# A change to a kernel

A Trainium2 kernel in raw Bass. Each change is traced through the code before it is run; then its result is given, and at the end why.

## The inputs

From the reference program:

~~~python
kernel_name = 'mk_gnn_ffn_d2_gnn_r32_12fd2e'
~~~

The reference program's inputs, by name, type and shape:

~~~text
x: float32 [3125, 256]
src: int32 [50000]
dst: int32 [50000]
L0_gnn_W1: float32 [256, 256]
L0_gnn_b1: float32 [256]
L0_gnn_W2: float32 [256, 256]
L0_gnn_b2: float32 [256]
L0_ffn_W_fx: float32 [256, 512]
L0_ffn_b_fx: float32 [512]
L0_ffn_W_x: float32 [256, 512]
L0_ffn_b_x: float32 [512]
L0_ffn_W_slice: float32 [64, 64]
L0_ffn_b_slice: float32 [64]
L0_ffn_W_q: float32 [64, 64]
L0_ffn_W_k: float32 [64, 64]
L0_ffn_W_v: float32 [64, 64]
L0_ffn_W_out: float32 [512, 256]
L0_ffn_b_out: float32 [256]
L0_ffn_temperature: float32 [1, 8, 1, 1]
L1_gnn_Wq: float32 [256, 256]
L1_gnn_bq: float32 [256]
L1_gnn_Wk: float32 [256, 256]
L1_gnn_bk: float32 [256]
L1_gnn_Wv: float32 [256, 256]
L1_gnn_bv: float32 [256]
L1_gnn_Wp: float32 [256, 256]
L1_gnn_bp: float32 [256]
L1_gnn_ln_g: float32 [256]
L1_gnn_ln_b: float32 [256]
L1_gnn_W1: float32 [1024, 256]
L1_gnn_b1: float32 [1024]
L1_gnn_W2: float32 [256, 1024]
L1_gnn_b2: float32 [256]
L1_ffn_router_w: float32 [32, 256]
L1_ffn_router_b: float32 [32]
L1_ffn_W1: float32 [32, 256, 64]
L1_ffn_b1: float32 [32, 64]
L1_ffn_W2: float32 [32, 64, 256]
L1_ffn_b2: float32 [32, 256]
~~~

## The kernel

This version passes the check below. Parts that the changes do not touch are left out, as marked.

~~~python
from contextlib import ExitStack
import numpy as np
import concourse.bass as bass
from concourse import mybir
F32 = mybir.dt.float32
BF16 = mybir.dt.bfloat16
I32 = mybir.dt.int32
U32 = mybir.dt.uint32
ALU = mybir.AluOpType
ACT = mybir.ActivationFunctionType
AX = mybir.AxisListType.X
P = 128
NODES = 3125
EDGES = 50000
C = 256
KC = C // P
TILES = -(-NODES // P)
ROWS = TILES * P
# ... lines 19 to 24 stand in the diff
STEP_TABLE = STEP_GROUPS * P
ADD_LAG = 6
SPREAD_LAG = 2
PAD_DST = ROWS
U = 4
SUMW = C + 1
H0, D0, G0 = 8, 64, 64
INNER = H0 * D0
H1, D1 = 8, 32
ACCW = C + H1
# ... lines 35 to 38 left out
EPS = 1e-5
def early(t, n):
    return isinstance(t, int) and t < n
def late(t, count, n):
    return isinstance(t, int) and t >= count - n
# ... lines 44 to 51 stand in the diff
            body(i - lag, (v - lag) % unroll)
    head = -(-(depth + unroll) // unroll)
    last = count // unroll
    for i in range(head * unroll):
        turn(i, i % unroll)
    with eng.Fori(head, last) as g:
        for v in range(unroll):
            turn(g * unroll + v, v)
    for i in range(last * unroll, count + depth):
        turn(i, i % unroll)
def landed(t, slot, unroll):
    return (t - slot) * (16 // unroll) + 16
class Chain:
    def __init__(self, eng, sem, start, length):
        self.eng, self.sem, self.start, self.length, self.n = eng, sem, start, length, 0
    def __call__(self, ins):
        ins.then_inc(self.sem, 1)
        self.n += 1
        assert self.n <= self.length
        self.eng.wait_ge(self.sem, self.start + self.n)
def chain(eng, sem, length, at=0):
    return lambda t: Chain(eng, sem, length * t + at, length)
WEIGHTS = ["l0_w1t", "l0_w2t", "l0_fx", "l0_slice_out", "l1_qt", "l1_kvt", "l1_pt", "l1_w1t", "l1_w2t",
# ... lines 75 to 88 stand in the diff
            return ctx.enter_context(nc.semaphore(name))
        def sb(name, shape, dt=F32):
            return ctx.enter_context(nc.sbuf_tensor(name, shape, dt))
# ... lines 92 to 98 left out
        wt_rows = wt_dram.rearrange("t p n -> p t n")
        out_rows = out.rearrange("(t p) c -> p t c", p=P)
        s_fence = sem("fence")
        def carry_waits(eng):
            eng.sem_inc(s_fence, 1)
        def fence(eng, signal, value):
            eng.wait_ge(signal, value)
            carry_waits(eng)
        bank = [ctx.enter_context(nc.psum_tensor(f"bank{i}", [P, 512], F32)) for i in range(8)]
        x = sb("x", [P, TILES, C])
        acc = sb("acc", [P, TILES * ACCW])
        q_tab = sb("q_tab", [P, TILES * C])
        ident = sb("ident", [P, P])
# ... lines 112 to 117 left out
        acc_off = sb("acc_off", [1, STEP_TABLE + STEP_UNROLL], I32)
        q_off = sb("q_off", [1, STEP_TABLE + STEP_UNROLL], I32)
        w = {name: sb("w_" + name, list(a[name].shape)) for name in WEIGHTS}
        bias = {name: sb("b_" + name, [P, a[name].shape[1]]) for name in BIASES}
        slice_out = sb("slice_out", [P, INNER // P, C])
        b1_mlp = sb("b1_mlp", [P, MC])
        w_logits = sb("w_logits", [P, KC, INNER])
# ... lines 125 to 150 stand in the diff
        s_dchain, s_pchain = sem("table_chain_dve"), sem("table_chain_pool")
        s_below, s_bound = sem("chunk_ends_compared"), sem("tile_ends_counted")
# ... lines 153 to 156 left out
        with ExitStack() as scope:
            def sc(name, shape, dt=F32):
                return scope.enter_context(nc.sbuf_tensor(name, shape, dt))
# ... lines 160 to 175 left out
            def _(sp):
# ... lines 177 to 180 left out
                for name in BIASES:
                    sp.dma_start(bias[name][:], a[name].broadcast_to((P, a[name].shape[1]))).then_inc(s_w, 16)
# ... lines 183 to 209 left out
            def _(dve):
# ... lines 211 to 227 left out
                for j in range(JR):
                    link(dve.tensor_scalar(passed[:], bound[:], step_no[:, j:j + 1], None, ALU.is_lt))
                    link(dve.tensor_reduce(step_tile[:, j:j + 1], passed[:], AX, ALU.add))
                    dve.tensor_tensor(step_chunk[:, j:j + 1], step_no[:, j:j + 1], step_tile[:, j:j + 1],
                                      ALU.subtract).then_inc(s_chunk, 1)
                link(dve.tensor_scalar(tile_row0[:], step_tile[:], float(P), None, ALU.mult))
                dve.wait_ge(s_gathered, 16 * JR)
                for j in range(JR):
                    dve.tensor_copy(edges_f[:, j, 0:P], edges_i[:, j, 0:P]).then_inc(s_rel, 1)
                    dve.tensor_scalar(edges_f[:, j, P:2 * P], edges_i[:, j, P:2 * P], tile_row0[:, j:j + 1], None,
                                      ALU.subtract).then_inc(s_rel, 1)
# ... lines 239 to 241 left out
                dve.tensor_scalar(acc_off[:, ADD_LAG:ADD_LAG + STEP_TABLE], bank[3][0:1, :], float(ACCW), None, ALU.mult).then_inc(s_tab, 1)
                dve.tensor_scalar(q_off[:, SPREAD_LAG:SPREAD_LAG + STEP_TABLE], bank[3][0:1, :], float(C), None, ALU.mult).then_inc(s_tab, 1)
                dve.wait_ge(s_tab, 4)
            @block.tensor
            def _(pe):
# ... lines 247 to 251 left out
                for j in range(JR):
                    cols = slice(j * P, (j + 1) * P)
                    pe.wait_ge(s_rel, 2 * j + 2)
# ... lines 255 to 261 stand in the diff
        s_mm, s_added = sem("a_product_ready"), sem("a_added")
        s_nchain, s_addchain = sem("a_norm_chain"), sem("a_add_chain")
        s_kept, s_zeroed = sem("a_xn_kept"), sem("a_mean_tables_zeroed")
        with ExitStack() as scope:
            def sc(name, shape, dt=F32):
                return scope.enter_context(nc.sbuf_tensor(name, shape, dt))
            xn = sc("a_xn", [P, 2, C])
            xnt = sc("a_xnt", [P, 2, C])
# ... lines 270 to 277 left out
            def _(sp):
                sp.dma_start(w_xt[:], a["w_xt"]).then_inc(s_wx, 16)
                sp.dma_start(b_x[:], a["b_x"]).then_inc(s_wx, 16)
                for table in sums_dram:
                    sp.dma_start(table.rearrange("(t p) w -> p t w", p=P),
                                 q_tab[:, 0:SUMW].unsqueeze(1).broadcast_to((P, TILES + 1, SUMW))).then_inc(s_zeroed, 16)
                sp.wait_ge(s_zeroed, 16 * U)
# ... lines 285 to 288 left out
            def _(dve):
# ... lines 290 to 293 left out
                for h in range(H0):
                    dve.tensor_scalar(bx_cols[:, h, :], ones[0:D0, :], b_x[:, h:h + 1], None, ALU.mult).then_inc(s_bcol, 1)
                dve.wait_ge(s_fold_mm, 1)
                scale = inv_temp[:].unsqueeze(2).broadcast_to((P, H0, G0))
                for k in range(KC):
                    dve.tensor_tensor(w_logits[:, k, :].rearrange(per_head, h=H0), bank[k][:].rearrange(per_head, h=H0),
                                      scale, ALU.mult).then_inc(s_fold, 1)
                link(dve.tensor_tensor(b_logits[:].rearrange(per_head, h=H0), bank[2][:].rearrange(per_head, h=H0),
                                       bias["b_slice"][:].unsqueeze(1).broadcast_to((P, H0, G0)), ALU.add))
                dve.tensor_tensor(b_logits[:].rearrange(per_head, h=H0), b_logits[:].rearrange(per_head, h=H0),
                                  scale, ALU.mult).then_inc(s_fold, 1)
                dve.tensor_tensor(b1_mlp[:], bank[3][:, 0:MC], w["l1_b1"][:], ALU.add).then_inc(s_fold, 1)
                for k in range(KC):
                    dve.tensor_scalar(w["l1_w1t"][:, k, :], w["l1_w1t"][:, k, :], w["ln_g"][:, k:k + 1], None,
# ... lines 308 to 326 stand in the diff
                def copy(t, u):
                    act.wait_ge(s_xt, t + 1)
                    if not early(t, 2):
                        act.wait_ge(s_mm, t - 1)
                    act.copy(xnt[:, u, :], bank[4 + u][:, 0:C]).then_inc(s_xtc, 1)
# ... lines 332 to 338 stand in the diff
                pe.wait_ge(s_wx, 32)
                pe.wait_ge(s_bcol, H0)
                for h in range(H0):
                    cols = slice(h * G0, (h + 1) * G0)
                    for k in range(KC):
# ... lines 344 to 350 left out
                def turn_rows(t, u):
                    pe.wait_ge(s_xn, t + 1)
                    if not early(t, 2):
                        pe.wait_ge(s_xtc, t - 1)
# ... lines 355 to 357 left out
                def product(t, u):
                    pe.wait_ge(s_xtc, t + 1)
                    if not early(t, 2):
                        pe.wait_ge(s_added, t - 1)
                    for k in range(KC):
# ... lines 363 to 369 stand in the diff
        s_max, s_target = sem("m_duplicates_found"), sem("m_target_ready")
        s_spread, s_spreadc = sem("m_spread_ready"), sem("m_spread_copied")
        s_sum, s_total = sem("m_sum_ready"), sem("m_total_copied")
        s_seg = [sem(f"m_first_ends_landed{u}") for u in range(2)]
        s_add = [sem(f"m_rows_added{u}") for u in range(U)]
        with ExitStack() as scope:
            def sc(name, shape, dt=F32):
                return scope.enter_context(nc.sbuf_tensor(name, shape, dt))
# ... lines 378 to 397 left out
            def _(act):
                def copy_spread(s, u):
                    act.wait_ge(s_spread, s + 1)
                    if not early(s, U):
                        act.wait_ge(s_sum, s - (U - 1))
                    act.copy(spread[:, u % U, :], bank[u % 2][:, 0:P]).then_inc(s_spreadc, 1)
# ... lines 404 to 410 left out
            def _(pool):
# ... lines 412 to 416 left out
                def add(s, u):
# ... lines 418 to 425 left out
                for u in range(U):
                    pool.wait_ge(s_add[u], 16 * (STEPS_RUN // U))
            @block.vector
            def _(dve):
# ... lines 430 to 432 left out
                dve.tensor_scalar(to_spare[:], src_step[:], -1.0, spare[:], ALU.mult, ALU.add).then_inc(s_const, 1)
                dve.wait_ge(s_const, 5)
                def find_earlier(s, u):
                    if u % E == 0:
                        dve.wait_ge(s_seg[u // E], landed(s, u, G))
                    dve.scalar_tensor_tensor(out=earlier[:, u % 2, :], in0=first_row[:, u, :], scalar=src_step[:, bass.ds(s, 1)],
                                             in1=before[:], op0=ALU.is_equal, op1=ALU.mult).then_inc(s_dup, 1)
# ... lines 440 to 444 left out
                def any_earlier(s, u):
                    dve.wait_ge(s_dup, s + 1)
                    dve.tensor_reduce(dup[:, u % E:u % E + 1], earlier[:, u % 2, :], AX, ALU.max).then_inc(s_max, 1)
# ... lines 448 to 450 left out
                def choose(s, u):
                    dve.wait_ge(s_max, s + 1)
                    if not early(s, E):
                        dve.wait_ge(s_add[u % U], landed(s, u % U, U) - 16)
                    dve.scalar_tensor_tensor(out=target[:, u:u + 1], in0=dup[:, u % E:u % E + 1],
                                             scalar=to_spare[:, bass.ds(s, 1)], in1=src_step[:, bass.ds(s, 1)],
                                             op0=ALU.mult, op1=ALU.add).then_inc(s_target, 1)
                pipeline(dve, STEPS_RUN, G, [(2, find_earlier), (2, make_onehot), (2, any_earlier), (2, compare),
# ... lines 459 to 469 stand in the diff
                    if not early(s, 2):
                        pe.wait_ge(s_spreadc, s - 1)
                    pe.matmul(bank[u % 2][:, 0:P], onehot[:, u % E, :], equal[:, u % E, :], start=True, stop=True).then_inc(s_spread, 1)
                def sum_rows(s, u):
                    pe.wait_ge(s_spreadc, s + 1)
                    if not early(s, 2):
                        pe.wait_ge(s_total, s - 1)
# ... lines 477 to 503 stand in the diff
            def _(sp):
                def load(t, u):
# ... lines 506 to 517 stand in the diff
            def _(pool):
                pool.memset(wsum[:], 0.0).then_inc(s_init, 1)
                pool.wait_ge(s_init, 1)
                def sum_weights(t, u):
                    if not early(t, 1):
# ... lines 523 to 555 stand in the diff
                    dve.tensor_tensor(soft[:, u, :, :], soft[:, u, :, :],
                                      hmax[:].unsqueeze(2).broadcast_to((P, H0, G0)), ALU.subtract).then_inc(s_shift, 1)
                def weigh(t, u):
                    dve.wait_ge(s_exp, t + 1)
                    link = Chain(dve, s_c3, 3 * t, 3)
                    link(dve.tensor_reduce(hsum[:], soft[:, u, :, :], AX, ALU.add))
                    link(dve.reciprocal(hsum[:], hsum[:]))
# ... lines 563 to 576 stand in the diff
                def copy_xnt(t, u):
# ... lines 578 to 590 stand in the diff
                    pe.wait_ge(s_wgt, t + 1)
                    for m in range(INNER // P):
                        mm = pe.matmul(bank[5 + m // 2][:, (m % 2) * C:(m % 2 + 1) * C], soft_flat[:, u, m * P:(m + 1) * P],
                                       xn[:, u, :], start=(early(t, 1) and m % 2 == 0), stop=False, skip_group_check=True)
                    mm.then_inc(s_u, 1)
                    if not early(t, 1):
                        pe.wait_ge(s_wtc, t)
                    for m in range(INNER // P):
                        mm = pe.transpose(bank[7][:, m * P:(m + 1) * P], soft_flat[:, u, m * P:(m + 1) * P], ident[:])
                    mm.then_inc(s_wt, 1)
                def logits(t, u):
                    pe.wait_ge(s_xtc, t + 1)
# ... lines 603 to 617 stand in the diff
                    pe.wait_ge(s_xn, t + 1)
                    if not early(t, 1):
                        pe.wait_ge(s_xtc, t)
                    for k in range(KC):
                        mm = pe.transpose(bank[2][:, k * P:(k + 1) * P], xn[:, u, k * P:(k + 1) * P], ident[:])
                    mm.then_inc(s_xt, 1)
                def turn_mean(t, u):
                    pe.wait_ge(s_mean, t + 1)
# ... lines 626 to 634 stand in the diff
            def sc(name, shape, dt=F32):
                return scope.enter_context(nc.sbuf_tensor(name, shape, dt))
            MI = INNER // P
            un = q_tab[:, 0:MI * C].rearrange("p (m c) -> p m c", m=MI)
            norm = sc("c_norm", [P, MI])
# ... lines 640 to 661 left out
            def _(dve):
                count = [0]
                def link(ins):
                    ins.then_inc(s_cv, 1)
                    count[0] += 1
                    dve.wait_ge(s_cv, count[0])
# ... lines 668 to 751 left out
            def _(sp):
                sp.wait_ge(s_cv, C_LAST)
                pairs = attended.rearrange("p (m two) c -> p two m c", two=2)
# ... lines 755 to 764 stand in the diff
            def sc(name, shape, dt=F32):
                return scope.enter_context(nc.sbuf_tensor(name, shape, dt))
            wt = sc("d_wt", [P, 2, INNER])
            xn, xnt = sc("d_xn", [P, 2, C]), sc("d_xnt", [P, 2, C])
# ... lines 769 to 771 left out
            def _(sp):
                def load(t, u):
                    if not early(t, 2):
                        sp.wait_ge(s_o, t - 1)
                    sp.dma_start(wt[:, u:u + 1, :], wt_rows[:, bass.ds(t, 1), :]).then_inc(s_load[u], 16)
                pipeline(sp, TILES, 2, [(0, load)])
# ... lines 778 to 784 stand in the diff
                def keep(t, u):
                    dve.wait_ge(s_qkv, t + 1)
                    dve.tensor_tensor(q_tab[:, bass.ds(t * C, C)], bank[4 + u][:, 0:C], bias["bq"][:], ALU.add
                                      ).then_inc(s_q, 1)
# ... lines 789 to 804 stand in the diff
                def copy_xnt(t, u):
                    act.wait_ge(s_xt, t + 1)
                    if not early(t, 2):
                        act.wait_ge(s_qkv, t - 1)
                    act.copy(xnt[:, u, :], bank[2 + u][:, 0:C]).then_inc(s_xtc, 1)
# ... lines 810 to 816 stand in the diff
            def _(pe):
                def project(t, u):
                    pe.wait_ge(s_xtc, t + 1)
# ... lines 820 to 824 left out
                    for k in range(KC):
                        mm = pe.matmul(bank[6 + u][:], xnt[:, u, k * P:(k + 1) * P], w["l1_kvt"][:, k, :],
                                       start=(k == 0), stop=(k == KC - 1))
                    mm.then_inc(s_qkv, 1)
# ... lines 829 to 835 stand in the diff
                    mm.then_inc(s_o, 1)
                def turn_xn(t, u):
                    pe.wait_ge(s_xn, t + 1)
                    if not early(t, 2):
                        pe.wait_ge(s_xtc, t - 1)
# ... lines 841 to 847 stand in the diff
        s_land = [sem(f"e_kv_landed{u}") for u in range(E)]
        G = STEP_UNROLL
        with ExitStack() as scope:
            def sc(name, shape, dt=F32):
                return scope.enter_context(nc.sbuf_tensor(name, shape, dt))
# ... lines 853 to 873 left out
            def _(act):
                def exponent(s, u):
# ... lines 876 to 878 left out
                    act.activation(msg[:, u % M, C:ACCW], score[:, u % M, :], ACT.Exp).then_inc(s_exp, 1)
                def copy_onehot_t(s, u):
# ... lines 881 to 883 left out
                    act.copy(onehot_t[:, u % M, :], bank[u % 2][:, 0:P]).then_inc(s_ohc, 1)
                def fetch_index(s, u):
                    if not early(s, E):
                        fence(act, s_land[u % E], landed(s, u % E, E) - 16)
                    act.copy(index[:, u % E:u % E + 1], src_step[:, bass.ds(s, 1)]).then_inc(s_idx, 1)
                pipeline(act, STEPS_RUN, G, [(0, fetch_index), (3, exponent), (1, copy_onehot_t)])
# ... lines 890 to 900 stand in the diff
                    dve.tensor_scalar(onehot[:, u % E, :], iota_row[:], dst_step[:, bass.ds(s, 1)], None,
                                      ALU.is_equal).then_inc(s_oh, 1)
                def product(s, u):
                    dve.wait_ge(s_qe, s + 1)
                    dve.wait_ge(s_land[u % E], landed(s, u % E, E))
                    dve.scalar_tensor_tensor(out=prod[:, u % 2, :], in0=bank[2 + u % 2][:, 0:C], scalar=float(D1) ** -0.5,
                                             in1=kv[:, u % E, 0:C], op0=ALU.mult, op1=ALU.mult).then_inc(s_prod, 1)
# ... lines 908 to 920 left out
                def accumulate(s, u):
# ... lines 922 to 924 left out
                    row = acc[:, bass.ds(offsets[(u + ADD_LAG) % G], ACCW)]
                    dve.tensor_tensor(row, row, bank[4 + u % 2][:, 0:ACCW], ALU.add).then_inc(s_acc, 1)
                pipeline(dve, STEPS_RUN, G, [(3, product), (4, message), (3, scores), (0, make_onehot), (3, clip),
                                             (ADD_LAG, accumulate)], load_offsets)
# ... lines 929 to 938 stand in the diff
                        pe.wait_ge(s_ohc, s - 1)
                    pe.transpose(bank[u % 2][:, 0:P], onehot[:, u % E, :], ident[:]).then_inc(s_oht, 1)
# ... lines 941 to 947 left out
                def sum_messages(s, u):
# ... lines 949 to 951 left out
                    pe.matmul(bank[4 + u % 2][:, 0:ACCW], onehot[:, u % E, :], msg[:, u % M, :], start=True, stop=True
# ... lines 953 to 961 stand in the diff
        s_xn, s_xnt, s_xntc = sem("g_xn_ready"), sem("g_xn_transposed"), sem("g_xnt_copied")
# ... lines 963 to 965 left out
        s_c0, s_c1, s_c3, s_c4, s_c6 = sem("f_attended_chain"), sem("f_y_chain"), sem("f_down_chain"), sem("g_route_chain"), sem("g_out_chain")
        s_n0, s_n1, s_n3 = sem("f_feature_norm_chain"), sem("f_hn_chain"), sem("g_xn_chain")
        s_store = [sem(f"g_rows_stored{u}") for u in range(2)]
        with ExitStack() as scope:
            def sc(name, shape, dt=F32):
                return scope.enter_context(nc.sbuf_tensor(name, shape, dt))
            inv_den = sc("f_inv_den", [P, H1])
            wv, wvt, feat = (sc("f_" + n, [P, 2, C]) for n in ("wv", "wvt", "feat"))
            y = sc("f_y", [P, C])
            hn, hnt = sc("f_hn", [P, 2, C]), sc("f_hnt", [P, 2, C])
# ... lines 976 to 978 left out
            xn, xnt = sc("g_xn", [P, 2, C]), sc("g_xnt", [P, 2, C])
# ... lines 980 to 988 left out
            def _(sp):
                def store(t, u):
                    sp.wait_ge(s_done, t + 1)
                    sp.dma_start(out_rows[:, bass.ds(t, 1), :], res[:, u:u + 1, :]).then_inc(s_store[u], 16)
                pipeline(sp, TILES, 2, [(0, store)])
                for u in range(2):
                    sp.wait_ge(s_store[u], 16 * len(range(u, TILES, 2)))
# ... lines 996 to 999 left out
            def _(dve):
                heads = "p (h d) -> p h d"
                def row_of(t):
                    return x[:, bass.ds(t, 1), :].rearrange("p a c -> p (a c)")
                def attended(t, u):
                    if not early(t, 2):
                        dve.wait_ge(s_wvt, t - 1)
                    link = Chain(dve, s_c0, 2 * t, 2)
                    link(dve.tensor_scalar(inv_den[:], acc[:, bass.ds(t * ACCW + C, H1)], 1e-30, None, ALU.max))
                    link(dve.reciprocal(inv_den[:], inv_den[:]))
# ... lines 1010 to 1016 stand in the diff
                    link = Chain(dve, s_c1, 3 * t, 3)
# ... lines 1018 to 1034 stand in the diff
                        dve.wait_ge(s_pickt, t - 1)
                    link = Chain(dve, s_c4, 5 * t, 5)
                    link(dve.tensor_tensor(logit[:], bank[1][:, C:C + EXPERTS], bias["router_b"][:], ALU.add))
                    link(dve.tensor_reduce(best[:], logit[:], AX, ALU.max))
# ... lines 1039 to 1042 left out
                def finish(t, u):
                    dve.wait_ge(s_eo, t + 1)
                    if not early(t, 2):
                        dve.wait_ge(s_store[u], landed(t, u, 2) - 16)
                    dve.scalar_tensor_tensor(out=res[:, u, :], in0=bank[3][:, 0:C], scalar=0.0, in1=row_of(t),
                                             op0=ALU.max, op1=ALU.add).then_inc(s_done, 1)
# ... lines 1049 to 1054 left out
            def _(act):
                def relu(t, u):
                    for q in range(EQ):
# ... lines 1058 to 1060 left out
                        for i in range(QC):
                            m = q * QC + i
                            ins = act.activation(e_hidden[:, u, m, :], bank[6 + q % 2][:, i * P:(i + 1) * P], ACT.Relu,
                                                 bias=w["moe_b1"][:, m:m + 1])
# ... lines 1065 to 1071 left out
                def copy_xnt(t, u):
# ... lines 1073 to 1076 left out
                def gelu(t, u):
# ... lines 1078 to 1080 left out
                    for m in range(MC):
                        ins = act.activation(hidden[:, u, m, :], bank[4 + m // 4][:, (m % 4) * P:(m % 4 + 1) * P], ACT.Gelu,
                                             bias=b1_mlp[:, m:m + 1])
# ... lines 1084 to 1096 left out
            def _(pe):
# ... lines 1098 to 1143 left out
                def turn_xn(t, u):
# ... lines 1145 to 1230 left out
~~~

## The check

Each version is built for the chip and then run in the instruction-level simulator with its race detector on. The run must end, and the outputs must be finite and agree with the reference within bounds. A version can fail by a data race, a semaphore race, a deadlock, NaN or inf, wrong values, a read of memory that it has not written, or a refusal by the build. The simulator fills memory that was never written with NaN and refuses most reads of bytes that still belong to an earlier tile. The race detector takes semaphore waits and drains, with what follows from them, as order. Queue order serves between TensorE's matmuls and transposes, except in the row-tile case below; on another engine it does not order a compute instruction's write after an earlier compute instruction's read, whatever the distance. It also counts as data races, when nothing orders them, two engines on one PSUM bank and 32-partition quadrant, reads included; two matmuls from different row tiles of one tiling mode into one bank and quadrant; and two Pool instructions in which different Q7 cores both read or both write the same 16 partitions, the cores being counted from each operand's start partition. A wait on an engine's compute instruction covers its earlier compute instructions. Most reads of SBUF or PSUM bytes last written under another tensor's name are refused, padding included.

## Change 1, to the kernel above

~~~diff
--- before.py
+++ after.py
@@ -19,6 +19,7 @@
 CHUNKS = -(-EDGES // P)
 STEPS = CHUNKS + TILES - 1
 STEP_UNROLL = 16
+LOADS = 2
 SLOTS = 8
 STEPS_RUN = -(-STEPS // STEP_UNROLL) * STEP_UNROLL
 STEP_GROUPS = -(-(STEPS_RUN + 1) // P)
@@ -44,8 +45,8 @@
 def pipeline(eng, count, unroll, stages, begin=None):
     depth = max(lag for lag, _ in stages)
     def turn(i, v):
-        if begin is not None and v == 0:
-            begin(i)
+        if begin is not None:
+            begin(i, v)
         for lag, body in stages:
             if isinstance(i, int) and not 0 <= i - lag < count:
                 continue
@@ -75,14 +76,6 @@
            "router_t", "moe_w1", "moe_b1", "moe_w2", "moe_b2", "w_slice", "w_q", "w_k", "w_v", "b_fx_row",
            "l1_b1", "ln_g", "ln_b"]
 BIASES = ["b1", "b2", "b_slice", "b_out", "bq", "bkv", "bp", "b2m", "router_b", "temperature"]
-def layer_norm(dve, carry_waits, link, row, stats, mean_var, rstd, out, stats_ready, rstd_ready, count, out_ready):
-    carry_waits(dve)
-    link(dve.bn_stats(stats, row))
-    carry_waits(dve)
-    dve.bn_aggr(mean_var, stats).then_inc(stats_ready, 1)
-    dve.wait_ge(stats_ready, count)
-    dve.wait_ge(rstd_ready, count)
-    dve.tensor_scalar(out, row, mean_var[:, 0:1], rstd, ALU.subtract, ALU.mult).then_inc(out_ready, 1)
 def build(nc, a, out):
     with ExitStack() as ctx:
         def sem(name):
@@ -125,26 +118,34 @@
         b_logits = sb("b_logits", [P, INNER])
         moe_mask = sb("moe_mask", [EXPERTS, EXPERTS * HID], BF16)
         countdown = sb("countdown", [P, EXPERTS])
-        stats = sb("stats", [P, 3, 6])
-        mean_var = sb("mean_var", [P, 3, 2])
-        rstd = sb("rstd", [P, 3])
+        stats = sb("stats", [P, 3, 2, 6])
+        mean_var = sb("mean_var", [P, 3, 2, 2])
+        rstd = sb("rstd", [P, 3, 2])
         norm_sems = [(sem(f"stats_ready{i}"), sem(f"rstd_ready{i}"), sem(f"var_eps{i}")) for i in range(3)]
         norms_before = [0, 0, 0]
         def normalize_stages(i):
             stats_ready, rstd_ready, pool_chain = norm_sems[i]
             base = norms_before[i]
             norms_before[i] += TILES
-            st, mv, rs = stats[:, i, :], mean_var[:, i, :], rstd[:, i:i + 1]
             def pool_stage(pool):
                 def body(t, u):
+                    rs = rstd[:, i, u % 2:u % 2 + 1]
                     fence(pool, stats_ready, base + t + 1)
-                    pool.tensor_scalar(rs, mv[:, 1:2], EPS, None, ALU.add).then_inc(pool_chain, 1)
+                    pool.tensor_scalar(rs, mean_var[:, i, u % 2, 1:2], EPS, None, ALU.add).then_inc(pool_chain, 1)
                     pool.wait_ge(pool_chain, base + t + 1)
                     pool.tensor_tensor(rs, rs, neg_half[:], ALU.pow).then_inc(rstd_ready, 1)
                 return body
-            def dve_norm(dve, link, row, out, t, out_ready):
-                layer_norm(dve, carry_waits, link, row, st, mv, rs, out, stats_ready, rstd_ready, base + t + 1, out_ready)
-            return pool_stage, dve_norm
+            def measure(dve, link, row, t, u):
+                carry_waits(dve)
+                link(dve.bn_stats(stats[:, i, u % 2, :], row))
+                carry_waits(dve)
+                dve.bn_aggr(mean_var[:, i, u % 2, :], stats[:, i, u % 2, :]).then_inc(stats_ready, 1)
+            def apply(dve, row, out, t, u, out_ready):
+                dve.wait_ge(stats_ready, base + t + 1)
+                dve.wait_ge(rstd_ready, base + t + 1)
+                dve.tensor_scalar(out, row, mean_var[:, i, u % 2, 0:1], rstd[:, i, u % 2:u % 2 + 1], ALU.subtract, ALU.mult
+                                  ).then_inc(out_ready, 1)
+            return pool_stage, measure, apply
         s_x, s_w, s_rows = sem("x_in"), sem("weights_in"), sem("dst_rows_in")
         s_gathered = sem("step_rows_gathered")
         s_const, s_acc0 = sem("constants_ready"), sem("acc_zeroed")
@@ -255,7 +256,7 @@
                     pe.transpose(bank[1][:, cols], edges_f[:, j, 0:P], ident[:]).then_inc(s_tr, 1)
                     pe.transpose(bank[2][:, cols], edges_f[:, j, P:2 * P], ident[:]).then_inc(s_tr, 1)
                     pe.transpose(bank[3][0:1, cols], step_tile[:, j:j + 1], ident[:]).then_inc(s_tr, 1)
-        pool_norm, dve_norm = normalize_stages(0)
+        pool_norm, measure, apply = normalize_stages(0)
         s_fold_mm, s_fold, s_bcol = sem("fold_products"), sem("folded"), sem("bias_columns")
         s_fchain = sem("fold_chain")
         s_xn, s_xt, s_xtc = sem("a_xn_ready"), sem("a_xn_transposed"), sem("a_xnt_copied")
@@ -308,19 +309,21 @@
                                       ALU.mult).then_inc(s_fold, 1)
                 link(dve.tensor_tensor(bias["b1"][:], bias["b1"][:], bias["b2"][:], ALU.add))
                 dve.wait_ge(s_fold, 2 * KC + 2)
-                def norm(t, u):
+                def row_of(t):
+                    return x[:, bass.ds(t, 1), :].rearrange("p a c -> p (a c)")
+                def normalize(t, u):
                     if not early(t, 2):
                         dve.wait_ge(s_xt, t - 1)
                         dve.wait_ge(s_kept, t - 1)
-                    link = Chain(dve, s_nchain, t, 1)
-                    dve_norm(dve, link, x[:, bass.ds(t, 1), :].rearrange("p a c -> p (a c)"), xn[:, u, :], t, s_xn)
+                    apply(dve, row_of(t), xn[:, u, :], t, u, s_xn)
                 def add(t, u):
                     dve.wait_ge(s_mm, t + 1)
                     row = x[:, bass.ds(t, 1), :].rearrange("p a c -> p (a c)")
                     link = Chain(dve, s_addchain, t, 1)
                     link(dve.tensor_tensor(row, row, bank[6 + u][:, 0:C], ALU.add))
                     dve.tensor_tensor(row, row, bias["b1"][:], ALU.add).then_inc(s_added, 1)
-                pipeline(dve, TILES, 2, [(0, norm), (1, add)])
+                pipeline(dve, TILES, 2, [(0, lambda t, u: measure(dve, Chain(dve, s_nchain, t, 1), row_of(t), t, u)),
+                                         (1, normalize), (3, add)])
                 dve.wait_ge(s_added, TILES)
             @block.scalar
             def _(act):
@@ -332,7 +335,7 @@
                 def keep(t, u):
                     act.wait_ge(s_xn, t + 1)
                     act.copy(acc[:, bass.ds(t * ACCW, C)], xn[:, u, :]).then_inc(s_kept, 1)
-                pipeline(act, TILES, 2, [(0, keep), (0, copy)])
+                pipeline(act, TILES, 2, [(1, keep), (1, copy)])
                 act.wait_ge(s_kept, TILES)
             @block.tensor
             def _(pe):
@@ -363,7 +366,7 @@
                         mm = pe.matmul(bank[6 + u][:, 0:C], xnt[:, u, k * P:(k + 1) * P], w["l0_w1t"][:, k, :],
                                        start=(k == 0), stop=(k == KC - 1))
                     mm.then_inc(s_mm, 1)
-                pipeline(pe, TILES, 2, [(0, turn_rows), (1, product)])
+                pipeline(pe, TILES, 2, [(1, turn_rows), (2, product)])
         E = SLOTS
         G = STEP_UNROLL
         s_oh, s_eq, s_dup, s_const = sem("m_onehot_ready"), sem("m_equal_ready"), sem("m_earlier_ready"), sem("m_constants_ready")
@@ -459,11 +462,12 @@
                                              (5, choose)])
             @block.tensor
             def _(pe):
-                offsets = []
-                def load_offsets(i):
-                    offsets[:] = nc.values_load_multi_w_load_instructions(
-                        acc_off[0:1, bass.ds(i, G)], engines=(mybir.EngineType.PE,), min_val=0,
-                        max_val=(TILES - 1) * ACCW)[1]
+                offsets = [None] * G
+                def load_offsets(i, v):
+                    if v % LOADS == 0:
+                        offsets[v:v + LOADS] = nc.values_load_multi_w_load_instructions(
+                            acc_off[0:1, bass.ds(i, LOADS)], engines=(mybir.EngineType.PE,), min_val=0,
+                            max_val=(TILES - 1) * ACCW)[1]
                 def count_ends(s, u):
                     pe.wait_ge(s_oh, s + 1)
                     pe.wait_ge(s_eq, s + 1)
@@ -477,27 +481,28 @@
                     pe.matmul(bank[2 + u % 2][:, 0:SUMW], spread[:, u % U, :],
                               acc[:, bass.ds(offsets[(u + ADD_LAG) % G], SUMW)], start=True, stop=True).then_inc(s_sum, 1)
                 pipeline(pe, STEPS_RUN, G, [(ADD_LAG, sum_rows), (4, count_ends)], load_offsets)
-        pool_norm, dve_norm = normalize_stages(0)
+        pool_norm, measure, apply = normalize_stages(0)
         s_mean, s_meant, s_meantc = sem("b_mean_ready"), sem("b_mean_transposed"), sem("b_meant_copied")
         s_mm2 = sem("b_product_ready")
         s_xn, s_xt, s_xtc = sem("b_xn_ready"), sem("b_xn_transposed"), sem("b_xnt_copied")
         s_log, s_shift, s_exp, s_wgt = sem("b_logits_ready"), sem("b_shifted"), sem("b_exp_ready"), sem("b_weights_ready")
         s_wsum, s_u, s_wt, s_wtc = sem("b_weights_summed"), sem("b_sliced"), sem("b_weights_transposed"), sem("b_wt_copied")
         s_c0, s_c1, s_c2, s_c3 = sem("b_mean_chain"), sem("b_norm_chain"), sem("b_shift_chain"), sem("b_weigh_chain")
-        s_init = sem("b_zeroed")
+        s_init, s_added = sem("b_zeroed"), sem("b_added")
         s_store = [sem(f"b_wt_stored{u}") for u in range(2)]
         s_load = [sem(f"b_sums_landed{u}") for u in range(2)]
         wsum = sb("wsum", [P, INNER])
         with ExitStack() as scope:
             def sc(name, shape, dt=F32):
                 return scope.enter_context(nc.sbuf_tensor(name, shape, dt))
-            mean, meant = sc("b_mean", [P, 2, C]), sc("b_meant", [P, 2, C])
-            xn, xnt = sc("b_xn", [P, 2, C]), sc("b_xnt", [P, 2, C])
-            soft = sc("b_soft", [P, 2, H0, G0])
-            soft_flat = soft[:].rearrange("p u h g -> p u (h g)")
+            mean, meant, xnt = sc("b_mean", [P, 2, C]), sc("b_meant", [P, 2, C]), sc("b_xnt", [P, 2, C])
             cnt, hmax, hsum = sc("b_cnt", [P, 1]), sc("b_hmax", [P, H0]), sc("b_hsum", [P, H0])
             wt = sc("b_wt", [P, 2, INNER])
-            sums = q_tab[:, 0:2 * U * SUMW].rearrange("p (u k w) -> p u k w", u=2, k=U)
+            n_sums, n_xn = 2 * U * SUMW, 4 * C
+            sums = q_tab[:, 0:n_sums].rearrange("p (u k w) -> p u k w", u=2, k=U)
+            xn = q_tab[:, n_sums:n_sums + n_xn].rearrange("p (u c) -> p u c", u=4)
+            soft_flat = q_tab[:, n_sums + n_xn:n_sums + n_xn + 4 * INNER].rearrange("p (u n) -> p u n", u=4)
+            soft = soft_flat.rearrange("p u (h g) -> p u h g", h=H0)
             sums_of = sc("b_sums_of", [P, SUMW])
             block = scope.enter_context(nc.Block())
             @block.sync
@@ -506,12 +511,12 @@
                     if not early(t, 2):
                         sp.wait_ge(s_mean, t - 1)
                     for i, table in enumerate(sums_dram):
-                        sp.dma_start(sums[:, u, i, :], table.rearrange("(t p) w -> p t w", p=P)[:, bass.ds(t, 1), :]
-                                     ).then_inc(s_load[u], 16)
+                        sp.dma_start(sums[:, u % 2, i, :], table.rearrange("(t p) w -> p t w", p=P)[:, bass.ds(t, 1), :]
+                                     ).then_inc(s_load[u % 2], 16)
                 def store(t, u):
                     sp.wait_ge(s_wtc, t + 1)
-                    sp.dma_start(wt_rows[:, bass.ds(t, 1), :], wt[:, u:u + 1, :]).then_inc(s_store[u], 16)
-                pipeline(sp, TILES, 2, [(0, load), (4, store)])
+                    sp.dma_start(wt_rows[:, bass.ds(t, 1), :], wt[:, u % 2:u % 2 + 1, :]).then_inc(s_store[u % 2], 16)
+                pipeline(sp, TILES, 4, [(0, load), (6, store)])
                 for u in range(2):
                     sp.wait_ge(s_store[u], 16 * len(range(u, TILES, 2)))
             @block.gpsimd
@@ -523,33 +528,38 @@
                         pool.wait_ge(s_wsum, t)
                     fence(pool, s_wgt, t + 1)
                     pool.tensor_tensor(wsum[:], wsum[:], soft_flat[:, u, :], ALU.add).then_inc(s_wsum, 1)
-                pipeline(pool, TILES, 2, [(3, sum_weights), (1, pool_norm(pool))])
+                pipeline(pool, TILES, 4, [(6, sum_weights), (2, pool_norm(pool))])
                 pool.wait_ge(s_wsum, TILES)
             @block.vector
             def _(dve):
                 def node_mean(t, u):
                     if not early(t, 2):
                         dve.wait_ge(s_meant, t - 1)
-                    dve.wait_ge(s_load[u], U * landed(t, u, 2))
+                    dve.wait_ge(s_load[u % 2], U * landed(t, u % 2, 2))
+                    if not early(t, 1):
+                        dve.wait_ge(s_mean, t)
                     link = Chain(dve, s_c0, 3 * t, 3)
-                    link(dve.tensor_reduce(sums_of[:], sums[:, u, :, :].rearrange("p k w -> p w k"), AX, ALU.add))
+                    link(dve.tensor_reduce(sums_of[:], sums[:, u % 2, :, :].rearrange("p k w -> p w k"), AX, ALU.add))
                     link(dve.tensor_scalar(cnt[:], sums_of[:, C:SUMW], 1.0, None, ALU.max))
                     link(dve.reciprocal(cnt[:], cnt[:]))
-                    dve.tensor_scalar(mean[:, u, :], sums_of[:, 0:C], cnt[:], None, ALU.mult
+                    dve.tensor_scalar(mean[:, u % 2, :], sums_of[:, 0:C], cnt[:], None, ALU.mult
                                       ).then_inc(s_mean, 1)
-                def add_and_norm(t, u):
+                def row_of(t):
+                    return x[:, bass.ds(t, 1), :].rearrange("p a c -> p (a c)")
+                def add_and_measure(t, u):
                     dve.wait_ge(s_mm2, t + 1)
-                    if not early(t, 2):
-                        dve.wait_ge(s_u, t - 1)
-                    link = Chain(dve, s_c1, 2 * t, 2)
-                    row = x[:, bass.ds(t, 1), :].rearrange("p a c -> p (a c)")
-                    link(dve.tensor_tensor(row, row, bank[1][:, 0:C], ALU.add))
-                    dve_norm(dve, link, row, xn[:, u, :], t, s_xn)
+                    dve.tensor_tensor(row_of(t), row_of(t), bank[1][:, 0:C], ALU.add).then_inc(s_added, 1)
+                    dve.wait_ge(s_added, t + 1)
+                    measure(dve, Chain(dve, s_c1, t, 1), row_of(t), t, u)
+                def normalize(t, u):
+                    if not early(t, 4):
+                        dve.wait_ge(s_u, t - 3)
+                    apply(dve, row_of(t), xn[:, u, :], t, u, s_xn)
                 def shift(t, u):
                     dve.wait_ge(s_log, t + 1)
-                    if not early(t, 2):
-                        dve.wait_ge(s_wt, t - 1)
-                        dve.wait_ge(s_wsum, t - 1)
+                    if not early(t, 4):
+                        dve.wait_ge(s_wt, t - 3)
+                        dve.wait_ge(s_wsum, t - 3)
                     link = Chain(dve, s_c2, 2 * t, 2)
                     link(dve.tensor_tensor(soft_flat[:, u, :], bank[3][:], b_logits[:], ALU.add))
                     link(dve.tensor_reduce(hmax[:], soft[:, u, :, :], AX, ALU.max))
@@ -563,14 +573,14 @@
                     link(dve.tensor_scalar(hsum[:], hsum[:], valid[:, bass.ds(t, 1)], None, ALU.mult))
                     dve.tensor_tensor(soft[:, u, :, :], soft[:, u, :, :],
                                       hsum[:].unsqueeze(2).broadcast_to((P, H0, G0)), ALU.mult).then_inc(s_wgt, 1)
-                pipeline(dve, TILES, 2, [(3, weigh), (2, shift), (1, add_and_norm), (0, node_mean)])
+                pipeline(dve, TILES, 4, [(3, normalize), (5, weigh), (2, add_and_measure), (0, node_mean), (4, shift)])
             @block.scalar
             def _(act):
                 def copy_wt(t, u):
                     act.wait_ge(s_wt, t + 1)
                     if not early(t, 2):
-                        act.wait_ge(s_store[u], landed(t, u, 2) - 16)
-                    act.copy(wt[:, u, :], bank[7][:]).then_inc(s_wtc, 1)
+                        act.wait_ge(s_store[u % 2], landed(t, u % 2, 2) - 16)
+                    act.copy(wt[:, u % 2, :], bank[7][:]).then_inc(s_wtc, 1)
                 def exponent(t, u):
                     act.wait_ge(s_shift, t + 1)
                     act.activation(soft_flat[:, u, :], soft_flat[:, u, :], ACT.Exp).then_inc(s_exp, 1)
@@ -578,13 +588,13 @@
                     act.wait_ge(s_xt, t + 1)
                     if not early(t, 2):
                         act.wait_ge(s_log, t - 1)
-                    act.copy(xnt[:, u, :], bank[2][:, 0:C]).then_inc(s_xtc, 1)
+                    act.copy(xnt[:, u % 2, :], bank[2][:, 0:C]).then_inc(s_xtc, 1)
                 def copy_meant(t, u):
                     act.wait_ge(s_meant, t + 1)
                     if not early(t, 2):
                         act.wait_ge(s_mm2, t - 1)
-                    act.copy(meant[:, u, :], bank[0][:, 0:C]).then_inc(s_meantc, 1)
-                pipeline(act, TILES, 2, [(3, copy_wt), (2, exponent), (1, copy_xnt), (0, copy_meant)])
+                    act.copy(meant[:, u % 2, :], bank[0][:, 0:C]).then_inc(s_meantc, 1)
+                pipeline(act, TILES, 4, [(6, copy_wt), (1, copy_meant), (3, copy_xnt), (4, exponent)])
             @block.tensor
             def _(pe):
                 def slices(t, u):
@@ -603,15 +613,15 @@
                     if not early(t, 1):
                         pe.wait_ge(s_shift, t)
                     for k in range(KC):
-                        mm = pe.matmul(bank[3][:], xnt[:, u, k * P:(k + 1) * P], w_logits[:, k, :],
+                        mm = pe.matmul(bank[3][:], xnt[:, u % 2, k * P:(k + 1) * P], w_logits[:, k, :],
                                        start=(k == 0), stop=(k == KC - 1))
                     mm.then_inc(s_log, 1)
                 def project_mean(t, u):
                     pe.wait_ge(s_meantc, t + 1)
                     if not early(t, 1):
-                        pe.wait_ge(s_xn, t)
-                    for k in range(KC):
-                        mm = pe.matmul(bank[1][:, 0:C], meant[:, u, k * P:(k + 1) * P], w["l0_w2t"][:, k, :],
+                        pe.wait_ge(s_added, t)
+                    for k in range(KC):
+                        mm = pe.matmul(bank[1][:, 0:C], meant[:, u % 2, k * P:(k + 1) * P], w["l0_w2t"][:, k, :],
                                        start=(k == 0), stop=(k == KC - 1))
                     mm.then_inc(s_mm2, 1)
                 def turn_xn(t, u):
@@ -626,9 +636,9 @@
                     if not early(t, 1):
                         pe.wait_ge(s_meantc, t)
                     for k in range(KC):
-                        mm = pe.transpose(bank[0][:, k * P:(k + 1) * P], mean[:, u, k * P:(k + 1) * P], ident[:])
+                        mm = pe.transpose(bank[0][:, k * P:(k + 1) * P], mean[:, u % 2, k * P:(k + 1) * P], ident[:])
                     mm.then_inc(s_meant, 1)
-                pipeline(pe, TILES, 2, [(3, slices), (2, logits), (1, project_mean), (1, turn_xn), (0, turn_mean)])
+                pipeline(pe, TILES, 4, [(6, slices), (1, turn_mean), (4, logits), (3, turn_xn), (1, project_mean)])
         s_cv, s_cp, s_ca = sem("c_vector_steps"), sem("c_tensor_steps"), sem("c_exp_ready")
         s_pack = sem("c_slice_out_packed")
         with ExitStack() as scope:
@@ -755,10 +765,10 @@
                 for half in range(2):
                     sp.dma_start(slice_out[half * G0:(half + 1) * G0, :, :], pairs[:, half, :, :]).then_inc(s_pack, 16)
                 sp.wait_ge(s_pack, 32)
-        pool_norm, dve_norm = normalize_stages(0)
+        pool_norm, measure, apply = normalize_stages(0)
         s_o, s_xn, s_xt, s_xtc = sem("d_slices_ready"), sem("d_xn_ready"), sem("d_xn_transposed"), sem("d_xnt_copied")
         s_qkv, s_q, s_kv = sem("d_products_ready"), sem("d_queries_kept"), sem("d_kv_ready")
-        s_c1, s_zero = sem("d_norm_chain"), sem("d_acc_zeroed")
+        s_c1, s_zero, s_added = sem("d_norm_chain"), sem("d_acc_zeroed"), sem("d_added")
         s_load = [sem(f"d_wt_landed{u}") for u in range(2)]
         s_store = [sem(f"d_kv_stored{u}") for u in range(2)]
         with ExitStack() as scope:
@@ -778,7 +788,7 @@
             @block.gpsimd
             def _(pool):
                 pool.memset(acc[:], 0.0).then_inc(s_zero, 1)
-                pipeline(pool, TILES, 2, [(0, pool_norm(pool))])
+                pipeline(pool, TILES, 2, [(1, pool_norm(pool))])
                 pool.wait_ge(s_zero, 1)
             @block.vector
             def _(dve):
@@ -789,16 +799,20 @@
                     if not early(t, 2):
                         dve.wait_ge(s_store[u], landed(t, u, 2) - 16)
                     dve.tensor_tensor(kv[:, u, :], bank[6 + u][:], bias["bkv"][:], ALU.add).then_inc(s_kv, 1)
-                def add_and_norm(t, u):
+                def row_of(t):
+                    return x[:, bass.ds(t, 1), :].rearrange("p a c -> p (a c)")
+                def add_and_measure(t, u):
                     dve.wait_ge(s_o, t + 1)
+                    dve.tensor_tensor(row_of(t), row_of(t), bank[u][:, 0:C], ALU.add).then_inc(s_added, 1)
+                    dve.wait_ge(s_added, t + 1)
+                    link = Chain(dve, s_c1, 2 * t, 2)
+                    link(dve.tensor_tensor(row_of(t), row_of(t), bias["b_out"][:], ALU.add))
+                    measure(dve, link, row_of(t), t, u)
+                def normalize(t, u):
                     if not early(t, 2):
                         dve.wait_ge(s_xt, t - 1)
-                    link = Chain(dve, s_c1, 3 * t, 3)
-                    row = x[:, bass.ds(t, 1), :].rearrange("p a c -> p (a c)")
-                    link(dve.tensor_tensor(row, row, bank[u][:, 0:C], ALU.add))
-                    link(dve.tensor_tensor(row, row, bias["b_out"][:], ALU.add))
-                    dve_norm(dve, link, row, xn[:, u, :], t, s_xn)
-                pipeline(dve, TILES, 2, [(1, keep), (0, add_and_norm)])
+                    apply(dve, row_of(t), xn[:, u, :], t, u, s_xn)
+                pipeline(dve, TILES, 2, [(2, normalize), (1, add_and_measure), (4, keep)])
                 dve.wait_ge(s_q, TILES)
             @block.scalar
             def _(act):
@@ -810,7 +824,7 @@
                 def store(t, u):
                     act.wait_ge(s_kv, t + 1)
                     act.dma_start(kv_rows[:, bass.ds(t, 1), :], kv[:, u:u + 1, :]).then_inc(s_store[u], 16)
-                pipeline(act, TILES, 2, [(1, store), (0, copy_xnt)])
+                pipeline(act, TILES, 2, [(2, copy_xnt), (4, store)])
                 for u in range(2):
                     act.wait_ge(s_store[u], 16 * len(range(u, TILES, 2)))
             @block.tensor
@@ -829,7 +843,7 @@
                 def spread_slices(t, u):
                     pe.wait_ge(s_load[u], landed(t, u, 2))
                     if not early(t, 2):
-                        pe.wait_ge(s_xn, t - 1)
+                        pe.wait_ge(s_added, t - 1)
                     for m in range(INNER // P):
                         mm = pe.matmul(bank[u][:, 0:C], wt[:, u, m * P:(m + 1) * P], slice_out[:, m, :],
                                        start=(m == 0), stop=(m == INNER // P - 1))
@@ -841,7 +855,7 @@
                     for k in range(KC):
                         mm = pe.transpose(bank[2 + u][:, k * P:(k + 1) * P], xn[:, u, k * P:(k + 1) * P], ident[:])
                     mm.then_inc(s_xt, 1)
-                pipeline(pe, TILES, 2, [(1, project), (0, spread_slices), (0, turn_xn)])
+                pipeline(pe, TILES, 2, [(0, spread_slices), (2, turn_xn), (3, project)])
         s_idx, s_oh, s_oht, s_ohc = sem("e_index_ready"), sem("e_onehot_ready"), sem("e_onehot_transposed"), sem("e_oht_copied")
         s_qe, s_prod, s_clip, s_exp = sem("e_queries_spread"), sem("e_product_ready"), sem("e_scores_clipped"), sem("e_exp_ready")
         s_msg, s_sum, s_acc, s_c = sem("e_message_ready"), sem("e_sum_ready"), sem("e_accumulated"), sem("e_scores_ready")
@@ -890,11 +904,12 @@
             @block.vector
             def _(dve):
                 heads = "p (h d) -> p h d"
-                offsets = []
-                def load_offsets(i):
-                    offsets[:] = nc.values_load_multi_w_load_instructions(
-                        acc_off[0:1, bass.ds(i, G)], engines=(mybir.EngineType.DVE,), min_val=0,
-                        max_val=(TILES - 1) * ACCW)[1]
+                offsets = [None] * G
+                def load_offsets(i, v):
+                    if v == 0:
+                        offsets[:] = nc.values_load_multi_w_load_instructions(
+                            acc_off[0:1, bass.ds(i, G)], engines=(mybir.EngineType.DVE,), min_val=0,
+                            max_val=(TILES - 1) * ACCW)[1]
                 def make_onehot(s, u):
                     if not early(s, E):
                         dve.wait_ge(s_sum, s - (E - 1))
@@ -929,10 +944,11 @@
                 dve.wait_ge(s_acc, STEPS_RUN)
             @block.tensor
             def _(pe):
-                offsets = []
-                def load_offsets(i):
-                    offsets[:] = nc.values_load_multi_w_load_instructions(
-                        q_off[0:1, bass.ds(i, G)], engines=(mybir.EngineType.PE,), min_val=0, max_val=(TILES - 1) * C)[1]
+                offsets = [None] * G
+                def load_offsets(i, v):
+                    if v % LOADS == 0:
+                        offsets[v:v + LOADS] = nc.values_load_multi_w_load_instructions(
+                            q_off[0:1, bass.ds(i, LOADS)], engines=(mybir.EngineType.PE,), min_val=0, max_val=(TILES - 1) * C)[1]
                 def turn_onehot(s, u):
                     pe.wait_ge(s_oh, s + 1)
                     if not early(s, 2):
@@ -953,9 +969,9 @@
                               ).then_inc(s_sum, 1)
                 pipeline(pe, STEPS_RUN, G, [(5, sum_messages), (SPREAD_LAG, spread_queries), (1, turn_onehot)],
                          load_offsets)
-        pool_norm1, dve_norm1 = normalize_stages(0)
-        pool_norm2, dve_norm2 = normalize_stages(1)
-        pool_norm3, dve_norm3 = normalize_stages(2)
+        pool_norm1, measure1, apply1 = normalize_stages(0)
+        pool_norm2, measure2, apply2 = normalize_stages(1)
+        pool_norm3, measure3, apply3 = normalize_stages(2)
         s_wv, s_wvt, s_wvtc, s_y = sem("f_attended_ready"), sem("f_attended_transposed"), sem("f_attended_t_copied"), sem("f_y_ready")
         s_feat, s_hn, s_hnt, s_hntc = sem("f_features_ready"), sem("f_hn_ready"), sem("f_hn_transposed"), sem("f_hnt_copied")
         s_hid, s_gelu, s_down = sem("f_hidden_ready"), sem("f_gelu_ready"), sem("f_down_ready")
@@ -1010,7 +1026,8 @@
                     dve.tensor_tensor(wv[:, u, :].rearrange(heads, h=H1),
                                       acc[:, bass.ds(t * ACCW, C)].rearrange(heads, h=H1),
                                       inv_den[:].unsqueeze(2).broadcast_to((P, H1, D1)), ALU.mult).then_inc(s_wv, 1)
-                    dve_norm1(dve, Chain(dve, s_n0, t, 1), row_of(t), feat[:, u, :], t, s_feat)
+                    measure1(dve, Chain(dve, s_n0, t, 1), row_of(t), t, u)
+                    apply1(dve, row_of(t), feat[:, u, :], t, u, s_feat)
                 def y_and_norm(t, u):
                     dve.wait_ge(s_y, t + 1)
                     dve.wait_ge(s_feat, t + 1)
@@ -1018,17 +1035,19 @@
                     link(dve.tensor_tensor(y[:], bank[2][:, 0:C], feat[:, u, :], ALU.add))
                     link(dve.tensor_tensor(y[:], y[:], bias["bp"][:], ALU.add))
                     link(dve.tensor_tensor(row_of(t), row_of(t), y[:], ALU.add))
+                    measure2(dve, Chain(dve, s_n1, t, 1), y[:], t, u)
                     if not early(t, 2):
                         dve.wait_ge(s_hnt, t - 1)
-                    dve_norm2(dve, Chain(dve, s_n1, t, 1), y[:], hn[:, u, :], t, s_hn)
+                    apply2(dve, y[:], hn[:, u, :], t, u, s_hn)
                 def down_and_norm(t, u):
                     dve.wait_ge(s_down, t + 1)
                     link = Chain(dve, s_c3, 2 * t, 2)
                     link(dve.tensor_tensor(row_of(t), row_of(t), bank[3][:, 0:C], ALU.add))
                     link(dve.tensor_tensor(row_of(t), row_of(t), bias["b2m"][:], ALU.add))
+                    measure3(dve, Chain(dve, s_n3, t, 1), row_of(t), t, u)
                     if not early(t, 2):
                         dve.wait_ge(s_xnt, t - 1)
-                    dve_norm3(dve, Chain(dve, s_n3, t, 1), row_of(t), xn[:, u, :], t, s_xn)
+                    apply3(dve, row_of(t), xn[:, u, :], t, u, s_xn)
                 def route(t, u):
                     dve.wait_ge(s_route, t + 1)
                     if not early(t, 2):
~~~

### Trace

1. Hunks in order.
 - `LOADS = 2` is new. `pipeline` calls `begin(i, v)` every turn.
 - `layer_norm` goes. `stats`, `mean_var` and `rstd` get two slots per norm, and `normalize_stages` returns pool_stage, measure and apply.
 - Phase A (a_ names): measure at lag 0, normalize 1, add 3; ACT lag 1; PE lags 1 and 2.
 - M and E: PE offsets come two at a time; E's DVE still loads 16 at v == 0.
 - Phase B: unroll 4, four slots of `xn` and `soft` inside `q_tab`, semaphore b_added, new lags on every engine.
 - Phase D: new lags, d_added, split norm.
 - F/G: measure and apply are called in sequence.

2. Slots of the norm. TILES = 25. In B, u = (v - lag) % 4, so u % 2 is the parity of t, also where t = g*4 + v - lag. `measure` for t writes stats slot t%2, last read by `bn_aggr` of t-2. `apply(t-2)` waits stats_ready for that aggregate, and it is issued before measure(t): A, iterations t-1 and t; B, t+1 and t+2; D, t and t+1. The stats slot is free.

3. Does `bn_aggr(t)` overwrite `mean_var` while apply(t-2), on the same queue, still reads it? VectorE queue order does not settle a write after a read. `link(dve.bn_stats(...))` waits for that instruction's own increment, which covers apply(t-2). Pool's read of t-2 finished before apply(t-2), by `dve.wait_ge(rstd_ready, base + t + 1)`. Both readers are covered.

4. `rstd`: Pool writes slot t%2 after `fence(pool, stats_ready, base + t + 1)`. That increment belongs to bn_aggr(t), issued after apply(t-2), so the old reader is done. The pow follows a pool_chain wait. Bases for norm 0 are 0, 25, 50, 75. The Pool pipelines of A and F stand in left-out lines; those of B and D show even unrolls.

5. Phase A. Iteration i of DVE: measure(i), normalize(i-1), add(i-3). PE: turn_rows(i-1), product(i-2). product(i-2) needs add(i-4), in DVE iteration i-1, which needs product(i-4), PE iteration i-2. normalize(i-1) needs turn_rows(i-3), PE iteration i-2. At i = 0 only measure(0) runs; at 1 measure(1), normalize(0); the tail ends with add(24) at 27. No cycle. add(t) writes the x row after s_mm t+1, which follows s_xn for that tile, so apply's read of the row precedes it. Chain length 1 matches the single link.

6. Offsets. STEPS = 391 + 24 = 415, STEPS_RUN = 416, table 512 + 16 = 528. In sum_rows `(u + ADD_LAG) % G` equals v, and index v receives acc_off[i - v%2 + v%2] = acc_off[i], the value for s = i - 6. `begin` runs before the bodies. The tail runs turns 416 to 421 and loads 416, 418, 420, the last covering 421 < 528. Odd v uses the pair loaded one turn before. In E the PE pipeline has depth 5 and loads to 421 at most; the body of spread_queries is left out, but slot v holds the same table entry as before. The entries ahead of the lag were within the old load's range as well.

7. Phase B space. n_sums = 2*4*257 = 2056, n_xn = 1024, soft 2048: total 5128 of 6400 floats. The ranges are disjoint and every use is under the name q_tab. `load`, apply and shift write each slot before it is read. Scoped tensors shrink by 6144 bytes per partition; the norm tables grow by 108. Matmul operands in q_tab are fp32 SBUF at multiples of 4 bytes.

8. Phase B order, iteration i. DVE: normalize(i-3), weigh(i-5), add_and_measure(i-2), node_mean(i), shift(i-4). PE: slices(i-6), turn_mean(i-1), logits(i-4), turn_xn(i-3), project_mean(i-1). ACT: copy_wt(i-6), copy_meant(i-1), copy_xnt(i-3), exponent(i-4). Could these interlock?
 - project_mean(i-1) waits s_added i-1, from add_and_measure(i-2) in the same DVE iteration; that needs project_mean(i-2), PE iteration i-1.
 - turn_xn(i-3) needs normalize(i-3), first in DVE iteration i, needing Pool's iteration i-1, whose sum_weights(i-7) needs weigh(i-7), DVE i-2.
 - shift(i-4) needs logits(i-4), which needs copy_xnt(i-4), ACT i-1, and shift(i-5), DVE i-1.
 - weigh(i-5) needs exponent(i-5), ACT i-1.
 - slices(i-6) needs weigh(i-6), DVE i-1, and copy_wt(i-7), ACT i-1.
 - node_mean(i) needs load(i) and turn_mean(i-2), PE i-1; SP reaches load(i) after store(i-7), fed by ACT i-1.
 Every edge goes back or earlier within the iteration. Turns 0-11 are unrolled, 12-23 looped, 24-30 the tail.

9. Phase B reuse.
 - normalize(t) waits `s_u` t-3, so slices(t-4), the last reader of the xn slot, is done; turn_xn(t-4) is earlier on PE.
 - shift(t) waits s_wt t-3 and s_wsum t-3, so PE and Pool have left soft slot t-4.
 - `hsum`: shift(t) follows weigh(t-1) on DVE, and weigh(t) waits s_exp t+1, which covers both.
 - `hmax`: the first link of shift(t) covers the earlier subtract.
 - `sums_of` and `cnt`: does reduce(t) overwrite a row still being read? The new `dve.wait_ge(s_mean, t)` answers that.
 - Bank 1: project_mean(t) waits s_added t, after add(t-1) read it. Bank 3 goes by s_shift, bank 0 by s_meantc, bank 2 by s_xtc, bank 7 by s_wtc.
 - s_load: U*landed gives 64 for t = 0, 1 and 128 for t = 2, 3; the next load on a slot waits s_mean t-1, so counts do not mix. copy_wt at t = 2 waits s_store 16.

10. Phase D. DVE: normalize(i-2), add_and_measure(i-1), keep(i-4); PE: spread_slices(i), turn_xn(i-2), project(i-3); ACT: copy_xnt(i-2), store(i-4). spread_slices(i) waits s_added i-1, add(i-2) in DVE i-1, freeing bank[u]; the b_out add does not read PSUM. keep(i-4) needs project(i-4), PE i-1, and store(i-6), ACT i-2. The chain uses two links of two. The old s_xn wait for the bank is replaced by this s_added. Lines 820-824 are left out.

11. F/G: measure2 and measure3 run before the waits on s_hnt and s_xnt, yet write only stats and mean_var; apply, which writes hn and xn, still follows the waits. The y read is ordered by its link.

12. No fault was found. The riskiest new access is the four-slot `soft` in q_tab, read by DVE, ACT, PE and Pool; `dve.wait_ge(s_wt, t - 3)` with `dve.wait_ge(s_wsum, t - 3)` closes it. The forecast is a pass, the remaining doubt lying in the unprinted Pool pipelines and project waits.

Verdict before the run: it passes the check (chance of passing: 86 in 100).

### Result

The version passed the check.

## Why change 1 passed

A near version failed with a data race:

~~~text
RaceCondition: Single-core race (core 0)
WRITE(b_sums_of) without proper synchronization with prior op READ(b_sums_of) which is DVE instruction #2268, but this WRITE is only synchronized with DVE instructions through #2267.
Prior Instruction I-3577 : DVE TensorScalarPtr wait:S[b_mean_chain]>=3 out=[dt.float32@b_mean_set:[[512, 128], [1, 256]]] in=[dt.float32@b_sums_of_set:[[257, 128], [1, 256]], dt.float32@b_cnt_set:[[1, 128], [1, 1]]] op0=AluOpType.mult reverse0=False op1=AluOpType.bypass reverse1=False apply_transpose=False is_tensor_scalar_addr=False is_scalar_tensor_tensor=False is_tensor_tensor_scan=False negate_second_output=False  update:S[b_mean_ready]++1
[cut]
~~~

From that version to this one:

~~~diff
--- before.py
+++ after.py
@@ -537,4 +537,6 @@
                         dve.wait_ge(s_meant, t - 1)
                     dve.wait_ge(s_load[u % 2], U * landed(t, u % 2, 2))
+                    if not early(t, 1):
+                        dve.wait_ge(s_mean, t)
                     link = Chain(dve, s_c0, 3 * t, 3)
                     link(dve.tensor_reduce(sums_of[:], sums[:, u % 2, :, :].rearrange("p k w -> p w k"), AX, ALU.add))
~~~

The weakest place is `sums_of`, one buffer that every `node_mean` rewrites. The first link of tile t, the `tensor_reduce`, writes it; the last instruction, the `tensor_scalar` into `mean`, reads it and increments only `s_mean`, so the chain of that tile never waits on it.

At DVE turn 1 the lag-2 `add_and_measure` and all longer lags are skipped, and `early(t, 2)` skips the `s_meant` wait. Without the added lines, nothing orders the reduce of tile 1 after the read of tile 0. The near version's message names that reader: `b_mean_chain>=3` is the end of tile 0's chain, and the order stopped at #2267, one short of #2268. The write is not identified by number; it is likely tile 1's reduce. `dve.wait_ge(s_mean, t)` waits on the read itself. From turn 2 on, `add_and_measure(i-2)` sits between and its waits cover the earlier read.

The old kernel ran `add_and_norm(0)` at turn 1 before `node_mean(1)`, and its `s_mm2` wait follows `s_mean`.

The rule is the check's: queue order on DVE does not order a write after an earlier read; the message applies it. The Trainium skill measures stale read-after-write on that engine, not this case; a chip was not run.

The trace in hindsight. The forecast was right. Step 9 decided it: it asked whether the reduce overwrites a row still being read and answered with `dve.wait_ge(s_mean, t)`. It did not single out tile 1, the only bare trip, and step 12 ranked `soft` as the riskiest access instead.

Step 8 is false in one number for DVE: "24-30 the tail". The DVE pipeline's depth is 5, so its turns end at 29; 30 holds for the engines with lag 6.

Step 4 rested on left-out Pool pipelines of A and F, step 6 on the left-out `spread_queries`, step 10 on left-out `project` lines. The pass settles these doubts for the simulator.

To carry over. When pipeline lags are raised or stages reordered, run the first turns with the skipped stages removed, and check for each single-buffered scratch on VectorE that a wait still covers its last read before the next tile's write.
